# A change to a kernel

A Trainium2 kernel in Tile for eight cores. Each change is traced through the code before it is run; then its result is given, and at the end why.

## The inputs

From the reference program:

~~~python
kernel_name = 'mk_decoder_postln_d1_seqx_r4_93de76'
~~~

The reference program's inputs, by name, type and shape, before any split over the cores:

~~~text
x: bfloat16 [8, 256, 512]
ctx_2048: bfloat16 [8, 256, 512]
L0_attn_Wq: bfloat16 [512, 512]
L0_attn_Wk: bfloat16 [512, 512]
L0_attn_Wv: bfloat16 [512, 512]
L0_attn_Wo: bfloat16 [512, 512]
L0_attn_Wdown: bfloat16 [32, 32]
L0_attn_Wup: bfloat16 [32, 32]
L0_xattn_decay: bfloat16 [1, 16, 1]
L0_ffn_gate_cp: bfloat16 [8134]
L0_ffn_up_cp: bfloat16 [8134]
L0_ffn_down_cp: bfloat16 [8134]
~~~

## The kernel

This version passes the check below.

~~~python
import numpy as np
import ml_dtypes
import concourse.bass as bass
from concourse import mybir
BF = mybir.dt.bfloat16
F32 = mybir.dt.float32
AF = mybir.ActivationFunctionType
OP = mybir.AluOpType
AX = mybir.AxisListType
GROUPS = [list(range(8))]
NC_PTS = 8134
N_W = 1 << 20
STEP = (NC_PTS - 1) / (N_W - 1)
EPS = 1e-5
SC = 2.0 ** -30
RCLAMP = 1e24 * SC
VMAX = float(np.finfo(np.float32).max) / 512 * SC * SC
PAD = 2 + 3 * NC_PTS + 16
def input_shard_spec():
    return {
        "x": (("core_a", "core_b", "hbm"), None, None),
        "ctx_2048": (("core_a", "core_b", "hbm"), None, None),
        "L0_attn_Wq": (("core_a", "core_b"), "hbm"),
        "L0_attn_Wk": (("core_a", "core_b"), "hbm"),
        "L0_attn_Wv": (("core_a", "core_b"), "hbm"),
        "L0_attn_Wo": (("core_a", "core_b"), "hbm"),
    }
def _catmull(f):
    return np.stack([
        0.5 * (-f + 2 * f * f - f ** 3),
        0.5 * (2 - 5 * f * f + 3 * f ** 3),
        0.5 * (f + 4 * f * f - 3 * f ** 3),
        0.5 * (-f * f + f ** 3),
    ])
def _base(r):
    return 1016 * r + (5 * r) // 8 - 2
def _spline_tables():
    p = np.arange(128.0)
    s = (p - 63.5) / 64
    basis = np.stack([s ** 0, s, 2 * s ** 2 - 1, 4 * s ** 3 - 3 * s])
    pinv = np.linalg.pinv(basis.T)
    q = np.arange(8192)
    t0 = 128 * q * STEP
    i0 = np.minimum(np.floor(t0).astype(int), NC_PTS - 2)
    d = t0 - i0
    u = d[None, :] + STEP * p[:, None]
    c0 = np.einsum("kp,jpq->jkq", pinv, _catmull(u))
    c1 = np.einsum("kp,jpq->jkq", pinv, _catmull(u - 1))
    seg0 = np.zeros((5, 4, 8192))
    seg1 = np.zeros((5, 4, 8192))
    seg0[:4] = c0
    seg1[1:] = c1
    high = u >= 1
    first = (d + STEP * 64 < 1) | (i0 >= NC_PTS - 2)
    high[:, i0 >= NC_PTS - 2] = False
    a = np.where(first, seg0, seg1)
    b = np.where(first, seg1 - seg0, seg0 - seg1)
    mask = np.where(first[None], high, ~high)
    table = np.zeros((8, 2, 2, 4, 8, 512), np.float32)
    for r in range(8):
        for half in range(2):
            qq = 1024 * r + 512 * half + np.arange(512)
            t = np.arange(512)
            start = _base(r) + 127 * (4 * half + t // 128) + t % 128
            for o in range(5):
                c = i0[qq] - 1 + o
                live = (np.abs(a[o][:, qq]).sum(0) + np.abs(b[o][:, qq]).sum(0)) > 0
                c = np.clip(c, 0, NC_PTS - 1)
                j = c - start
                assert np.all((j[live] >= 0) & (j[live] < 8)), (r, half, o)
                for kind, co in ((0, a), (1, b)):
                    for k in range(4):
                        tt = t[live]
                        np.add.at(table[r, half, kind, k], (j[live], tt), co[o, k, qq][live])
    table = table.reshape(8, 128, 512)
    lhs = np.zeros((2, 2, 4, 8, 128), np.float32)
    lhs[:] = basis[None, None, :, None, :]
    lhs = lhs.reshape(128, 128).astype(ml_dtypes.bfloat16)
    mask = mask.astype(np.float32).reshape(128, 8, 1024).transpose(1, 0, 2)
    return table.astype(ml_dtypes.bfloat16), lhs, np.ascontiguousarray(mask).astype(np.uint8)
def kernel(tc, ins, outs):
    nc = tc.nc
    PE, DVE, ACT, POOL, SP = nc.tensor, nc.vector, nc.scalar, nc.gpsimd, nc.sync
    x_d = ins["x"]
    ctx_d = ins["ctx_2048"]
    out = outs[0]
    table, basis, mask = _spline_tables()
    bf = ml_dtypes.bfloat16
    tab_d = nc.inline_tensor(table, name="spl_table")
    mask_d = nc.inline_tensor(mask, name="spl_mask")
    cst = np.zeros((128, 136), np.float32)
    cst[:, :128] = np.eye(128)
    cst[:, 128:132] = np.kron(np.eye(4), np.ones((32, 1)))
    cst_d = nc.inline_tensor(cst.astype(bf), name="consts")
    bas = np.zeros((128, 320), np.float32)
    bas[:, :128] = basis.astype(np.float32)
    bas[:8, 128:192] = np.tile(np.eye(8), (1, 8))
    bas[:4, 192:320] = np.kron(np.eye(4), np.ones((1, 32)))
    bas_d = nc.inline_tensor(bas.astype(bf), name="spl_basis")
    pad_d = nc.dram_tensor("cp_pad", [PAD], BF)
    scale = float(1.0 / np.sqrt(32.0))
    from contextlib import ExitStack
    with ExitStack() as top:
        sb = top.enter_context(tc.tile_pool(name="sb", bufs=1))
        psS = top.enter_context(tc.tile_pool(name="psS", bufs=3, space=bass.MemoryType.PSUM))
        psA = top.enter_context(tc.tile_pool(name="psA", bufs=2, space=bass.MemoryType.PSUM))
        def bank(shape, dt=F32):
            return psA.tile(shape, dt, name="a", tag="a")
        def two_banks(shape):
            return psS.tile(shape, F32, name="s", tag="s")
        def evac(eng, o, i):
            if eng is ACT:
                ACT.copy(out=o, in_=i)
            else:
                eng.tensor_copy(out=o, in_=i)
        allQK = sb.tile([128, 8, 2, 2, 128], BF, name="allQK")
        allVO = sb.tile([128, 8, 2, 2, 128], BF, name="allVO")
        allGU = sb.tile([128, 8, 2, 1024], BF, name="allGU")
        allD = sb.tile([128, 8, 1024], BF, name="allD")
        every = [sb.tile([128, 8, 512], BF, name=f"every{t}") for t in range(2)]
        cc = top.enter_context(tc.collective(
            replica_groups=GROUPS, sems=6,
            shared_outs=[allQK[:], allVO[:], allGU[:], allD[:], every[0][:], every[1][:]]))
        wqk = sb.tile([128, 2, 256], BF, name="wqk")
        wvo = sb.tile([128, 2, 256], BF, name="wvo")
        c_sb = sb.tile([128, 136], BF, name="c_sb")
        wds = sb.tile([128, 32], BF, name="wds")
        wus = sb.tile([128, 32], BF, name="wus")
        x_sb = sb.tile([128, 2, 512], BF, name="x_sb")
        ctx_sb = sb.tile([128, 2, 512], BF, name="ctx_sb")
        b_sb = sb.tile([128, 320], BF, name="b_sb")
        spl_l = b_sb[:, 0:128]
        dec = sb.tile([4, 4], BF, name="dec")
        cps = [ins[n] for n in ("L0_ffn_gate_cp", "L0_ffn_up_cp", "L0_ffn_down_cp")]
        ident = c_sb[:, 0:128]
        def stacked(w):
            return bass.AP(w.tensor, w.offset, [[0, 4], [32, 32], [1, 32]])
        wd_d, wu_d = ins["L0_attn_Wdown"], ins["L0_attn_Wup"]
        SP.dma_start(out=wqk[:, 0], in_=ins["L0_attn_Wq"][:, :])
        ACT.dma_start(out=c_sb[:], in_=cst_d[:])
        SP.dma_start(out=wqk[:, 1], in_=ins["L0_attn_Wk"][:, :])
        ACT.dma_start(out=wds[:], in_=stacked(wd_d[:, :]))
        SP.dma_start(out=pad_d[2:2 + NC_PTS], in_=cps[0][:])
        ACT.dma_start(out=pad_d[2 + NC_PTS:2 + 2 * NC_PTS], in_=cps[1][:])
        SP.dma_start(out=wvo[:, 0], in_=ins["L0_attn_Wv"][:, :])
        ACT.dma_start(out=wvo[:, 1], in_=ins["L0_attn_Wo"][:, :])
        SP.dma_start(out=pad_d[2 + 2 * NC_PTS:2 + 3 * NC_PTS], in_=cps[2][:])
        ACT.dma_start(out=wus[:], in_=stacked(wu_d[:, :]))
        SP.dma_start(out=x_sb[:], in_=x_d[0].rearrange("(t p) d -> p t d", p=128))
        ACT.dma_start(out=b_sb[:], in_=bas_d[:])
        with nc.allow_non_contiguous_dma(reason="16 elements"):
            ACT.dma_start(out=dec[:], in_=ins["L0_xattn_decay"].rearrange("a (c h) b -> h (a c b)", h=4))
        SP.dma_start(out=ctx_sb[:], in_=ctx_d[0].rearrange("(t p) d -> p t d", p=128))
        POOL.dma_start(out=pad_d[0:2], in_=cps[0][0:2])
        POOL.dma_start(out=pad_d[2 + 3 * NC_PTS:], in_=cps[0][0:PAD - 2 - 3 * NC_PTS])
        pid = POOL.partition_id()
        tab = sb.tile([128, 512], BF, name="tab")
        POOL.dma_start(out=tab[:], in_=tab_d[bass.ds(pid, 1), :, :].rearrange("a p t -> (a p) t"))
        msk = sb.tile([128, 1024], mybir.dt.uint8, name="msk")
        POOL.dma_start(out=msk[:], in_=mask_d[bass.ds(pid, 1), :, :].rearrange("a p t -> (a p) t"))
        base = pid * 1016 + (pid * 5) // 8
        cpw = sb.tile([8, 3, 1024], BF, name="cpw")
        for m in range(3):
            src0 = pad_d[bass.ds(base + m * NC_PTS, 1)]
            POOL.dma_start(
                out=cpw[:, m, :].rearrange("j (b s) -> j b s", b=8),
                in_=bass.AP(src0.tensor, src0.offset, [[1, 8], [127, 8], [1, 128]]))
        mhalf = sb.tile([128, 1], F32, name="mhalf")
        DVE.memset(mhalf[:], -0.5)
        ones = sb.tile([128, 128], BF, name="ones")
        DVE.memset(ones[:], 1.0)
        negm = sb.tile([128, 2, 4, 128], BF, name="negm")
        DVE.memset(negm[:], 0.0)
        v_aug = sb.tile([128, 2, 16, 33], BF, name="v_aug")
        DVE.memset(v_aug[:, :, :, 32:33], 1.0)
        def block_diag(src, name):
            o = sb.tile([128, 128], BF, name=name)
            DVE.tensor_tensor(out=o[:].rearrange("p (b r) -> p b r", b=4),
                              in0=src[:].rearrange("p (o r) -> p o r", o=1).to_broadcast([128, 4, 32]),
                              in1=c_sb[:, 128:132].rearrange("p (b o) -> p b o", o=1).to_broadcast([128, 4, 32]), op=OP.mult)
            return o
        def fold(w, rhs, dst, eng):
            pw = bank([128, 2, 2, 128])
            for c in range(2):
                for i in range(2):
                    PE.matmul(pw[:, c, i], lhsT=w[:, i, 128 * c:128 * c + 128], rhs=rhs[i], start=True, stop=True)
            evac(eng, dst[:], pw[:])
        bdq = block_diag(wds, "bdq")
        mineQK = sb.tile([128, 2, 2, 128], BF, name="mineQK")
        fold(wqk, (bdq[:], bdq[:]), mineQK, DVE)
        cc.remote_dma_broadcast_einops(allQK[:], mineQK[:], remote_sem=cc.sems[0], repeat="R p c i o -> S p R c i o")
        cc.wait_inc(cc.sems[0], 16, acquire=[allQK[:]])
        bdu = block_diag(wus, "bdu")
        bdv = sb.tile([128, 128], BF, name="bdv")
        bdqT = sb.tile([128, 128], BF, name="bdqT")
        pt = bank([128, 128], BF)
        PE.transpose(pt[:], bdq[:], ident)
        ACT.copy(out=bdqT[:], in_=pt[:])
        pt = bank([128, 128])
        PE.matmul(pt[:], lhsT=bdqT[:], rhs=bdu[:], start=True, stop=True)
        ACT.copy(out=bdv[:], in_=pt[:])
        mineVO = sb.tile([128, 2, 2, 128], BF, name="mineVO")
        fold(wvo, (bdv[:], ident), mineVO, ACT)
        cc.remote_dma_broadcast_einops(allVO[:], mineVO[:], remote_sem=cc.sems[1], repeat="R p c i o -> S p R c i o")
        cc.wait_inc(cc.sems[1], 16, acquire=[allVO[:]])
        def across(W, c, i):
            return W[:].rearrange("p (oc h) c i o -> p oc h c i o", h=2)[:, :, c // 2, c % 2, i]
        mineW = sb.tile([128, 3, 1024], BF, name="mineW")
        rep = b_sb[0:8, 128:192]
        def spline(m):
            prod = sb.tile([128, 512], BF, name="prod", bufs=2)
            pr = bank([128, 512])
            for h in range(2):
                PE.matmul(pr[64 * h:64 * h + 64], lhsT=rep, rhs=cpw[:, m, 512 * h:512 * h + 512], start=True, stop=True,
                          tile_position=(0, 64 * h), skip_group_check=True)
            DVE.tensor_tensor(out=prod[:], in0=pr[:], in1=tab[:], op=OP.mult)
            A = two_banks([128, 2, 512])
            B = two_banks([128, 2, 512])
            for half in range(2):
                for kind, T in ((0, A), (1, B)):
                    lo = 64 * half + 32 * kind
                    PE.matmul(T[:, half], lhsT=spl_l[lo:lo + 32, :], rhs=prod[lo:lo + 32, :],
                              start=True, stop=(kind == 1))
            tmp = sb.tile([128, 2, 512], BF, name="spl_tmp", bufs=2)
            DVE.tensor_tensor(out=tmp[:], in0=B[:], in1=msk[:].rearrange("p (h t) -> p h t", h=2), op=OP.mult)
            for half in range(2):
                PE.matmul(A[:, half], lhsT=ident, rhs=tmp[:, half], start=False, stop=True)
            fl = A[:].rearrange("p h t -> p (h t)")
            w = 4 if m < 2 else 16
            ACT.copy(out=mineW[:, m].rearrange("p (c i) -> p c i", c=w),
                     in_=fl.rearrange("p (i c) -> p c i", c=w))
        def transposed(src):
            pt = bank([128, 4, 256], BF)
            for t in range(2):
                for c in range(4):
                    PE.transpose(pt[:, c, 128 * t:128 * t + 128], src[:, t, 128 * c:128 * c + 128], ident)
            return pt
        xT = sb.tile([128, 4, 256], BF, name="xT")
        pt = transposed(x_sb)
        DVE.tensor_copy(out=xT[:, 0:2], in_=pt[:, 0:2])
        ACT.copy(out=xT[:, 2:4], in_=pt[:, 2:4])
        for m in range(2):
            spline(m)
        cc.remote_dma_broadcast_einops(allGU[:], mineW[:, 0:2], remote_sem=cc.sems[2], repeat="R p m f -> S p R m f")
        cc.wait_inc(cc.sems[2], 16, acquire=[allGU[:]])
        kv = sb.tile([128, 4, 256], F32, name="kv")
        rT = sb.tile([128, 4, 256], BF, name="rT")
        rC = sb.tile([128, 4, 256], BF, name="rC")
        r1 = sb.tile([128, 2, 512], F32, name="r1")
        decf = sb.tile([128, 4], F32, name="decf")
        def scan_in():
            pt = transposed(ctx_sb)
            ACT.activation(out=kv[:], in_=pt[:], func=AF.Square, scale=float(np.sqrt(SC)))
            pdec = bank([128, 4])
            PE.matmul(pdec[:], lhsT=b_sb[0:4, 192:320], rhs=dec[:], start=True, stop=True)
            DVE.tensor_copy(out=decf[:], in_=pdec[:])
        def scan(c):
            DVE.tensor_tensor_scan(out=rT[:, c], data0=decf[:, c:c + 1].to_broadcast([128, 256]), data1=kv[:, c], initial=0.0,
                                   op0=OP.mult, op1=OP.add)
        def scan_out():
            DVE.tensor_scalar(out=rC[:], in0=rT[:], scalar1=-RCLAMP, scalar2=RCLAMP, op0=OP.max, op1=OP.min)
            for t in range(2):
                pr = bank([128, 512], BF)
                for c in range(4):
                    PE.transpose(pr[:, 128 * c:128 * c + 128], rC[:, c, 128 * t:128 * t + 128], ident)
                ACT.activation(out=r1[:, t], in_=pr[:], func=AF.Copy, bias=SC)
        scan_in()
        qk = sb.tile([128, 4, 2, 256], BF, name="qk")
        nmT = sb.tile([128, 2, 4, 128], BF, name="nmT")
        yN = sb.tile([128, 2, 512], BF, name="yN")
        yT = sb.tile([128, 4, 256], BF, name="yT")
        def proj(g, eng):
            pp = bank([128, 2, 256])
            for i in range(2):
                for c in range(4):
                    PE.matmul(pp[:, i], lhsT=allQK[:, 2 * g + c // 2, c % 2, i], rhs=xT[:, c, :],
                              start=(c == 0), stop=(c == 3))
            evac(eng, qk[:, g], pp[:])
        def vproj(t, eng):
            pv = bank([128, 512])
            for c in range(4):
                PE.matmul(pv[:].rearrange("p (r o) -> p r o", r=4), lhsT=xT[:, c, 128 * t:128 * t + 128],
                          rhs=across(allVO, c, 0), start=(c == 0), stop=(c == 3))
            evac(eng, v_aug[:, t, :, 0:32], pv[:].rearrange("p (h e) -> p h e", h=16))
        def scores_max(t, gp, hp):
            s = two_banks([128, 2, 2, 256])
            for j in range(2):
                for hl in range(2):
                    lo, g = 64 * hp + 32 * hl, 2 * gp + j
                    PE.matmul(s[:, hl, j], lhsT=qk[lo:lo + 32, g, 0, 128 * t:128 * t + 128], rhs=qk[lo:lo + 32, g, 1, :],
                              start=True, stop=True)
            nm = negm[:, t, 2 * gp:2 * gp + 2].rearrange("p j (h r) -> p h j r", h=4)[:, 2 * hp:2 * hp + 2, :, 0]
            DVE.tensor_reduce(out=nm, in_=s[:], axis=AX.X, op=OP.max, negate=True)
        def max_T(t, gp):
            pn = bank([128, 2, 128], BF)
            for j in range(2):
                PE.transpose(pn[:, j], negm[:, t, 2 * gp + j], ident)
            DVE.tensor_copy(out=nmT[:, t, 2 * gp:2 * gp + 2], in_=pn[:])
        Ps = {}
        def probs(t, gp, hp):
            st = two_banks([128, 2, 2, 256])
            for j in range(2):
                for kt in range(2):
                    for hl in range(2):
                        lo, g = 64 * hp + 32 * hl, 2 * gp + j
                        PE.matmul(st[:, hl, j, 128 * kt:128 * kt + 128], lhsT=qk[lo:lo + 32, g, 1, 128 * kt:128 * kt + 128],
                                  rhs=qk[lo:lo + 32, g, 0, 128 * t:128 * t + 128], start=True, stop=False)
                    for hl in range(2):
                        lo, g = 64 * hp + 32 * hl, 2 * gp + j
                        PE.matmul(st[:, hl, j, 128 * kt:128 * kt + 128], lhsT=ones[lo:lo + 32, :], rhs=nmT[lo:lo + 32, t, g, :],
                                  start=False, stop=True)
            P = sb.tile([128, 2, 2, 256], BF, name="P", bufs=4)
            ACT.activation(out=P[:], in_=st[:], func=AF.Exp, scale=scale)
            Ps[hp] = P
        def values(t, gp):
            y = bank([128, 8, 33])
            for hp in range(2):
                for j in range(2):
                    for hl in range(2):
                        hh = 4 * j + 2 * hp + hl
                        for kt in range(2):
                            PE.matmul(y[:, hh], lhsT=Ps[hp][:, hl, j, 128 * kt:128 * kt + 128], rhs=v_aug[:, kt, 8 * gp + hh, :],
                                      start=(kt == 0), stop=(kt == 1))
            rc = sb.tile([128, 8, 1], F32, name="rc", bufs=2)
            DVE.reciprocal(out=rc[:], in_=y[:, :, 32:33])
            DVE.tensor_tensor(out=yN[:, t, 256 * gp:256 * gp + 256].rearrange("p (h e) -> p h e", h=8), in0=y[:, :, 0:32],
                              in1=rc[:].to_broadcast([128, 8, 32]), op=OP.mult)
            py = bank([128, 2, 128], BF)
            for j in range(2):
                PE.transpose(py[:, j], yN[:, t, 256 * gp + 128 * j:256 * gp + 128 * j + 128], ident)
            ACT.copy(out=yT[:, 2 * gp:2 * gp + 2, 128 * t:128 * t + 128], in_=py[:])
        x2 = sb.tile([128, 2, 512], BF, name="x2")
        x2T = sb.tile([128, 2, 4, 128], BF, name="x2T")
        def ln_stats(src, name):
            st6 = sb.tile([128, 6], F32, name=name + "s6", bufs=2)
            mv = sb.tile([128, 2], F32, name=name + "mv", bufs=2)
            DVE.bn_stats(out=st6[:], in_=src)
            DVE.bn_aggr(out=mv[:], in_=st6[:])
            return mv
        def rsqrt(src, name):
            rs = sb.tile([128, 1], F32, name=name, bufs=2)
            POOL.tensor_tensor(out=rs[:], in0=src, in1=mhalf[:], op=OP.pow)
            return rs
        def norm12(t):
            po = bank([128, 512])
            PE.matmul(po[:], lhsT=ident, rhs=x_sb[:, t], start=True, stop=False)
            for g in range(4):
                PE.matmul(po[:].rearrange("p (r o) -> p r o", r=4), lhsT=yT[:, g, 128 * t:128 * t + 128],
                          rhs=across(allVO, g, 1), start=False, stop=(g == 3))
            mv1 = ln_stats(po[:], "l1")
            gt = sb.tile([128, 512], BF, name="gt", bufs=2)
            DVE.scalar_tensor_tensor(out=gt[:], in0=po[:], scalar=mv1[:, 0:1], in1=r1[:, t], op0=OP.subtract, op1=OP.mult)
            e1 = sb.tile([128, 4], F32, name="e1", bufs=2)
            DVE.tensor_scalar(out=e1[:, 0:1], in0=mv1[:, 1:2], scalar1=EPS, scalar2=EPS * SC * SC, op0=OP.add, op1=OP.mult)
            DVE.tensor_scalar(out=e1[:, 1:2], in0=mv1[:, 1:2], scalar1=EPS, scalar2=VMAX, op0=OP.add, op1=OP.mult)
            mv2 = ln_stats(gt[:], "l2")
            DVE.tensor_tensor(out=e1[:, 2:3], in0=mv2[:, 1:2], in1=e1[:, 0:1], op=OP.add)
            rs = rsqrt(e1[:, 2:3], "rs2")
            DVE.tensor_tensor(out=e1[:, 3:4], in0=mv2[:, 1:2], in1=e1[:, 1:2], op=OP.is_le)
            rm = sb.tile([128, 1], F32, name="rm", bufs=2)
            DVE.tensor_tensor(out=rm[:], in0=rs[:], in1=e1[:, 3:4], op=OP.mult)
            DVE.tensor_scalar(out=x2[:, t], in0=gt[:], scalar1=mv2[:, 0:1], scalar2=rm[:], op0=OP.subtract, op1=OP.mult)
            pt = bank([128, 4, 128], BF)
            for c in range(4):
                PE.transpose(pt[:, c], x2[:, t, 128 * c:128 * c + 128], ident)
            ACT.copy(out=x2T[:, t], in_=pt[:])
        inter = [sb.tile([128, 16, 128], BF, name=f"inter{t}") for t in range(2)]
        fin = [sb.tile([128, 512], BF, name=f"fin{t}") for t in range(2)]
        def gate_up(t, q4):
            gu = two_banks([128, 2, 4, 128])
            for j in range(4):
                ic = 4 * q4 + j
                for m in range(2):
                    W = allGU[:, ic // 2, m].rearrange("p (c i) -> p c i", c=4)
                    for c in range(4):
                        PE.matmul(gu[:, m, j], lhsT=W[:, c, 128 * (ic % 2):128 * (ic % 2) + 128], rhs=x2T[:, t, c, :],
                                  start=(c == 0), stop=(c == 3))
            si = sb.tile([128, 4, 128], BF, name="si", bufs=3)
            ACT.activation(out=si[:], in_=gu[:, 0], func=AF.Silu)
            DVE.tensor_tensor(out=inter[t][:, 4 * q4:4 * q4 + 4], in0=gu[:, 1], in1=si[:], op=OP.mult)
        def down(pd, t, q4):
            for ic in range(4 * q4, 4 * q4 + 4):
                rhs = allD[:].rearrange("p r (c h) -> p r c h", c=16)[:, :, ic, :]
                PE.matmul(pd[:].rearrange("p (r h) -> p r h", r=8), lhsT=inter[t][:, ic], rhs=rhs, start=False, stop=(ic == 15))
        def ffn(t):
            gate_up(t, 0)
            gate_up(t, 1)
            pd = bank([128, 512])
            PE.matmul(pd[:], lhsT=ident, rhs=x2[:, t], start=True, stop=False)
            down(pd, t, 0)
            gate_up(t, 2)
            down(pd, t, 1)
            gate_up(t, 3)
            down(pd, t, 2)
            down(pd, t, 3)
            return pd
        def finish(t, pd):
            mv = ln_stats(pd[:], "l3")
            e3 = sb.tile([128, 1], F32, name="e3", bufs=2)
            DVE.tensor_scalar(out=e3[:], in0=mv[:, 1:2], scalar1=EPS, scalar2=None, op0=OP.add)
            rs = rsqrt(e3[:], "rs3")
            DVE.tensor_scalar(out=fin[t][:], in0=pd[:], scalar1=mv[:, 0:1], scalar2=rs[:], op0=OP.subtract, op1=OP.mult)
            cc.remote_dma_broadcast_einops(every[t][:], fin[t][:], remote_sem=cc.sems[4 + t], repeat="R p f -> S p R f")
            cc.wait_inc(cc.sems[4 + t], 16, acquire=[every[t][:]])
            SP.dma_start(out=out[:, 128 * t:128 * t + 128, :].rearrange("b p d -> p b d"), in_=every[t][:])
        proj(0, DVE)
        proj(1, ACT)
        scores_max(0, 0, 0)
        scores_max(0, 0, 1)
        max_T(0, 0)
        proj(2, ACT)
        proj(3, ACT)
        vproj(0, ACT)
        vproj(1, ACT)
        steps = [(0, 0), (0, 1), (1, 0), (1, 1)]
        for i, (t, gp) in enumerate(steps):
            for hp in range(2):
                probs(t, gp, hp)
                if i < 3:
                    scores_max(*steps[i + 1], hp)
            if i < 3:
                max_T(*steps[i + 1])
            values(t, gp)
            if i == 0:
                spline(2)
                cc.remote_dma_broadcast_einops(allD[:], mineW[:, 2], remote_sem=cc.sems[3], repeat="R p f -> S p R f")
                cc.wait_inc(cc.sems[3], 16, acquire=[allD[:]])
                for c in range(4):
                    scan(c)
                scan_out()
            if i == 2:
                norm12(0)
        norm12(1)
        pd = ffn(0)
        finish(0, pd)
        pd = ffn(1)
        finish(1, pd)
~~~

## The check

Each version is built for the chip and then run in the instruction-level simulator with its race detector on. The run must end, and the outputs must be finite and agree with the reference within bounds. A version can fail by a data race, a semaphore race, a deadlock, NaN or inf, wrong values, a read of memory that it has not written, or a refusal by the build. The simulator fills memory that was never written with NaN and refuses most reads of bytes that still belong to an earlier tile. Tile gives a tile its slot at its first write; tiles of one tag take their slots in the order in which the code first writes them, while other ready work may be reordered; a deadlock over slots is found when the kernel is built.

## Change 1, to the kernel above

~~~diff
--- before.py
+++ after.py
@@ -88,15 +88,13 @@
     bf = ml_dtypes.bfloat16
     tab_d = nc.inline_tensor(table, name="spl_table")
     mask_d = nc.inline_tensor(mask, name="spl_mask")
-    cst = np.zeros((128, 136), np.float32)
+    cst = np.zeros((128, 452), np.float32)
     cst[:, :128] = np.eye(128)
     cst[:, 128:132] = np.kron(np.eye(4), np.ones((32, 1)))
+    cst[:, 132:260] = basis.astype(np.float32)
+    cst[:8, 260:324] = np.tile(np.eye(8), (1, 8))
+    cst[:4, 324:452] = np.kron(np.eye(4), np.ones((1, 32)))
     cst_d = nc.inline_tensor(cst.astype(bf), name="consts")
-    bas = np.zeros((128, 320), np.float32)
-    bas[:, :128] = basis.astype(np.float32)
-    bas[:8, 128:192] = np.tile(np.eye(8), (1, 8))
-    bas[:4, 192:320] = np.kron(np.eye(4), np.ones((1, 32)))
-    bas_d = nc.inline_tensor(bas.astype(bf), name="spl_basis")
     pad_d = nc.dram_tensor("cp_pad", [PAD], BF)
     scale = float(1.0 / np.sqrt(32.0))
     from contextlib import ExitStack
@@ -115,58 +113,62 @@
                 eng.tensor_copy(out=o, in_=i)
         allQK = sb.tile([128, 8, 2, 2, 128], BF, name="allQK")
         allVO = sb.tile([128, 8, 2, 2, 128], BF, name="allVO")
-        allGU = sb.tile([128, 8, 2, 1024], BF, name="allGU")
+        allGU = [sb.tile([128, 8, 2, 4, 128], BF, name=f"allGU{h}") for h in range(2)]
         allD = sb.tile([128, 8, 1024], BF, name="allD")
         every = [sb.tile([128, 8, 512], BF, name=f"every{t}") for t in range(2)]
         cc = top.enter_context(tc.collective(
-            replica_groups=GROUPS, sems=6,
-            shared_outs=[allQK[:], allVO[:], allGU[:], allD[:], every[0][:], every[1][:]]))
+            replica_groups=GROUPS, sems=7,
+            shared_outs=[allQK[:], allVO[:], allGU[0][:], allGU[1][:], allD[:], every[0][:], every[1][:]]))
+        top.enter_context(tc.manual_schedule())
         wqk = sb.tile([128, 2, 256], BF, name="wqk")
         wvo = sb.tile([128, 2, 256], BF, name="wvo")
-        c_sb = sb.tile([128, 136], BF, name="c_sb")
+        c_sb = sb.tile([128, 452], BF, name="c_sb")
         wds = sb.tile([128, 32], BF, name="wds")
         wus = sb.tile([128, 32], BF, name="wus")
         x_sb = sb.tile([128, 2, 512], BF, name="x_sb")
         ctx_sb = sb.tile([128, 2, 512], BF, name="ctx_sb")
-        b_sb = sb.tile([128, 320], BF, name="b_sb")
-        spl_l = b_sb[:, 0:128]
+        spl_l = c_sb[:, 132:260]
         dec = sb.tile([4, 4], BF, name="dec")
         cps = [ins[n] for n in ("L0_ffn_gate_cp", "L0_ffn_up_cp", "L0_ffn_down_cp")]
         ident = c_sb[:, 0:128]
         def stacked(w):
             return bass.AP(w.tensor, w.offset, [[0, 4], [32, 32], [1, 32]])
         wd_d, wu_d = ins["L0_attn_Wdown"], ins["L0_attn_Wup"]
-        SP.dma_start(out=wqk[:, 0], in_=ins["L0_attn_Wq"][:, :])
-        ACT.dma_start(out=c_sb[:], in_=cst_d[:])
-        SP.dma_start(out=wqk[:, 1], in_=ins["L0_attn_Wk"][:, :])
-        ACT.dma_start(out=wds[:], in_=stacked(wd_d[:, :]))
-        SP.dma_start(out=pad_d[2:2 + NC_PTS], in_=cps[0][:])
-        ACT.dma_start(out=pad_d[2 + NC_PTS:2 + 2 * NC_PTS], in_=cps[1][:])
-        SP.dma_start(out=wvo[:, 0], in_=ins["L0_attn_Wv"][:, :])
-        ACT.dma_start(out=wvo[:, 1], in_=ins["L0_attn_Wo"][:, :])
-        SP.dma_start(out=pad_d[2 + 2 * NC_PTS:2 + 3 * NC_PTS], in_=cps[2][:])
-        ACT.dma_start(out=wus[:], in_=stacked(wu_d[:, :]))
-        SP.dma_start(out=x_sb[:], in_=x_d[0].rearrange("(t p) d -> p t d", p=128))
-        ACT.dma_start(out=b_sb[:], in_=bas_d[:])
-        with nc.allow_non_contiguous_dma(reason="16 elements"):
-            ACT.dma_start(out=dec[:], in_=ins["L0_xattn_decay"].rearrange("a (c h) b -> h (a c b)", h=4))
-        SP.dma_start(out=ctx_sb[:], in_=ctx_d[0].rearrange("(t p) d -> p t d", p=128))
         POOL.dma_start(out=pad_d[0:2], in_=cps[0][0:2])
         POOL.dma_start(out=pad_d[2 + 3 * NC_PTS:], in_=cps[0][0:PAD - 2 - 3 * NC_PTS])
         pid = POOL.partition_id()
+        pid_sp = SP.partition_id()
         tab = sb.tile([128, 512], BF, name="tab")
+        msk = sb.tile([128, 1024], mybir.dt.uint8, name="msk")
+        cpw = sb.tile([8, 3, 1024], BF, name="cpw")
+        def windows(eng, p, m):
+            src0 = pad_d[bass.ds(p * 1016 + (p * 5) // 8 + m * NC_PTS, 1)]
+            eng.dma_start(out=cpw[:, m, :].rearrange("j (b s) -> j b s", b=8),
+                          in_=bass.AP(src0.tensor, src0.offset, [[1, 8], [127, 8], [1, 128]]))
+        def pad_copy(eng, m):
+            eng.dma_start(out=pad_d[2 + m * NC_PTS:2 + (m + 1) * NC_PTS], in_=cps[m][:])
+        pad_copy(SP, 0)
+        ACT.dma_start(out=c_sb[:], in_=cst_d[:])
+        pad_copy(SP, 1)
+        ACT.dma_start(out=wqk[:, 0], in_=ins["L0_attn_Wq"][:, :])
+        ACT.dma_start(out=wds[:], in_=stacked(wd_d[:, :]))
+        SP.dma_start(out=wqk[:, 1], in_=ins["L0_attn_Wk"][:, :])
+        SP.dma_start(out=x_sb[:], in_=x_d[0].rearrange("(t p) d -> p t d", p=128))
+        ACT.dma_start(out=wus[:], in_=stacked(wu_d[:, :]))
         POOL.dma_start(out=tab[:], in_=tab_d[bass.ds(pid, 1), :, :].rearrange("a p t -> (a p) t"))
-        msk = sb.tile([128, 1024], mybir.dt.uint8, name="msk")
         POOL.dma_start(out=msk[:], in_=mask_d[bass.ds(pid, 1), :, :].rearrange("a p t -> (a p) t"))
-        base = pid * 1016 + (pid * 5) // 8
-        cpw = sb.tile([8, 3, 1024], BF, name="cpw")
-        for m in range(3):
-            src0 = pad_d[bass.ds(base + m * NC_PTS, 1)]
-            POOL.dma_start(
-                out=cpw[:, m, :].rearrange("j (b s) -> j b s", b=8),
-                in_=bass.AP(src0.tensor, src0.offset, [[1, 8], [127, 8], [1, 128]]))
+        windows(SP, pid_sp, 0)
+        windows(SP, pid_sp, 1)
+        ACT.dma_start(out=wvo[:, 0], in_=ins["L0_attn_Wv"][:, :])
+        ACT.dma_start(out=wvo[:, 1], in_=ins["L0_attn_Wo"][:, :])
+        with nc.allow_non_contiguous_dma(reason="16 elements"):
+            ACT.dma_start(out=dec[:], in_=ins["L0_xattn_decay"].rearrange("a (c h) b -> h (a c b)", h=4))
+        pad_copy(ACT, 2)
+        SP.dma_start(out=ctx_sb[:], in_=ctx_d[0].rearrange("(t p) d -> p t d", p=128))
         mhalf = sb.tile([128, 1], F32, name="mhalf")
+        junk = sb.tile([128, 2], F32, name="junk")
         DVE.memset(mhalf[:], -0.5)
+        ACT.activation(out=junk[:, 0:1], in_=mhalf[:], func=AF.Exp)
         ones = sb.tile([128, 128], BF, name="ones")
         DVE.memset(ones[:], 1.0)
         negm = sb.tile([128, 2, 4, 128], BF, name="negm")
@@ -205,30 +207,37 @@
         cc.wait_inc(cc.sems[1], 16, acquire=[allVO[:]])
         def across(W, c, i):
             return W[:].rearrange("p (oc h) c i o -> p oc h c i o", h=2)[:, :, c // 2, c % 2, i]
-        mineW = sb.tile([128, 3, 1024], BF, name="mineW")
-        rep = b_sb[0:8, 128:192]
-        def spline(m):
-            prod = sb.tile([128, 512], BF, name="prod", bufs=2)
+        mineGU = sb.tile([128, 2, 2, 4, 128], BF, name="mineGU")
+        mineD = sb.tile([128, 16, 64], BF, name="mineD")
+        rep = c_sb[0:8, 260:324]
+        prods = {}
+        def spline_in(m):
+            prods[m] = sb.tile([128, 512], BF, name="prod", bufs=3)
             pr = bank([128, 512])
             for h in range(2):
                 PE.matmul(pr[64 * h:64 * h + 64], lhsT=rep, rhs=cpw[:, m, 512 * h:512 * h + 512], start=True, stop=True,
                           tile_position=(0, 64 * h), skip_group_check=True)
-            DVE.tensor_tensor(out=prod[:], in0=pr[:], in1=tab[:], op=OP.mult)
-            A = two_banks([128, 2, 512])
-            B = two_banks([128, 2, 512])
-            for half in range(2):
-                for kind, T in ((0, A), (1, B)):
-                    lo = 64 * half + 32 * kind
-                    PE.matmul(T[:, half], lhsT=spl_l[lo:lo + 32, :], rhs=prod[lo:lo + 32, :],
-                              start=True, stop=(kind == 1))
-            tmp = sb.tile([128, 2, 512], BF, name="spl_tmp", bufs=2)
-            DVE.tensor_tensor(out=tmp[:], in0=B[:], in1=msk[:].rearrange("p (h t) -> p h t", h=2), op=OP.mult)
-            for half in range(2):
-                PE.matmul(A[:, half], lhsT=ident, rhs=tmp[:, half], start=False, stop=True)
-            fl = A[:].rearrange("p h t -> p (h t)")
-            w = 4 if m < 2 else 16
-            ACT.copy(out=mineW[:, m].rearrange("p (c i) -> p c i", c=w),
-                     in_=fl.rearrange("p (i c) -> p c i", c=w))
+            DVE.tensor_tensor(out=prods[m][:], in0=pr[:], in1=tab[:], op=OP.mult)
+        def spline(m, half):
+            AB = two_banks([128, 2, 512])
+            for kind in range(2):
+                lo = 64 * half + 32 * kind
+                PE.matmul(AB[:, kind], lhsT=spl_l[lo:lo + 32, :], rhs=prods[m][lo:lo + 32, :], start=True, stop=(kind == 1))
+            tmp = sb.tile([128, 512], BF, name="spl_tmp", bufs=3)
+            DVE.tensor_tensor(out=tmp[:], in0=AB[:, 1], in1=msk[:, 512 * half:512 * half + 512], op=OP.mult)
+            PE.matmul(AB[:, 0], lhsT=ident, rhs=tmp[:], start=False, stop=True)
+            if m < 2:
+                ACT.copy(out=mineGU[:, half, m], in_=AB[:, 0].rearrange("p (i c) -> p c i", c=4))
+            else:
+                ACT.copy(out=mineD[:, :, 32 * half:32 * half + 32], in_=AB[:, 0].rearrange("p (i c) -> p c i", c=16))
+        def send_gu(half):
+            cc.remote_dma_broadcast_einops(allGU[half][:], mineGU[:, half], remote_sem=cc.sems[2 + half],
+                                           repeat="R p m c i -> S p R m c i")
+            cc.wait_inc(cc.sems[2 + half], 16, acquire=[allGU[half][:]])
+        def send_d():
+            cc.remote_dma_broadcast_einops(allD[:].rearrange("p r (c h) -> p r c h", c=16), mineD[:], remote_sem=cc.sems[4],
+                                           repeat="R p c h -> S p R c h")
+            cc.wait_inc(cc.sems[4], 16, acquire=[allD[:]])
         def transposed(src):
             pt = bank([128, 4, 256], BF)
             for t in range(2):
@@ -239,10 +248,6 @@
         pt = transposed(x_sb)
         DVE.tensor_copy(out=xT[:, 0:2], in_=pt[:, 0:2])
         ACT.copy(out=xT[:, 2:4], in_=pt[:, 2:4])
-        for m in range(2):
-            spline(m)
-        cc.remote_dma_broadcast_einops(allGU[:], mineW[:, 0:2], remote_sem=cc.sems[2], repeat="R p m f -> S p R m f")
-        cc.wait_inc(cc.sems[2], 16, acquire=[allGU[:]])
         kv = sb.tile([128, 4, 256], F32, name="kv")
         rT = sb.tile([128, 4, 256], BF, name="rT")
         rC = sb.tile([128, 4, 256], BF, name="rC")
@@ -252,7 +257,7 @@
             pt = transposed(ctx_sb)
             ACT.activation(out=kv[:], in_=pt[:], func=AF.Square, scale=float(np.sqrt(SC)))
             pdec = bank([128, 4])
-            PE.matmul(pdec[:], lhsT=b_sb[0:4, 192:320], rhs=dec[:], start=True, stop=True)
+            PE.matmul(pdec[:], lhsT=c_sb[0:4, 324:452], rhs=dec[:], start=True, stop=True)
             DVE.tensor_copy(out=decf[:], in_=pdec[:])
         def scan(c):
             DVE.tensor_tensor_scan(out=rT[:, c], data0=decf[:, c:c + 1].to_broadcast([128, 256]), data1=kv[:, c], initial=0.0,
@@ -264,7 +269,6 @@
                 for c in range(4):
                     PE.transpose(pr[:, 128 * c:128 * c + 128], rC[:, c, 128 * t:128 * t + 128], ident)
                 ACT.activation(out=r1[:, t], in_=pr[:], func=AF.Copy, bias=SC)
-        scan_in()
         qk = sb.tile([128, 4, 2, 256], BF, name="qk")
         nmT = sb.tile([128, 2, 4, 128], BF, name="nmT")
         yN = sb.tile([128, 2, 512], BF, name="yN")
@@ -297,6 +301,7 @@
                 PE.transpose(pn[:, j], negm[:, t, 2 * gp + j], ident)
             DVE.tensor_copy(out=nmT[:, t, 2 * gp:2 * gp + 2], in_=pn[:])
         Ps = {}
+        ys = {}
         def probs(t, gp, hp):
             st = two_banks([128, 2, 2, 256])
             for j in range(2):
@@ -309,22 +314,25 @@
                         lo, g = 64 * hp + 32 * hl, 2 * gp + j
                         PE.matmul(st[:, hl, j, 128 * kt:128 * kt + 128], lhsT=ones[lo:lo + 32, :], rhs=nmT[lo:lo + 32, t, g, :],
                                   start=False, stop=True)
-            P = sb.tile([128, 2, 2, 256], BF, name="P", bufs=4)
+            P = sb.tile([128, 2, 2, 256], BF, name="P", bufs=6)
             ACT.activation(out=P[:], in_=st[:], func=AF.Exp, scale=scale)
-            Ps[hp] = P
+            Ps[t, gp, hp] = P
         def values(t, gp):
-            y = bank([128, 8, 33])
+            y = ys[t, gp] = bank([128, 8, 33])
             for hp in range(2):
                 for j in range(2):
                     for hl in range(2):
                         hh = 4 * j + 2 * hp + hl
                         for kt in range(2):
-                            PE.matmul(y[:, hh], lhsT=Ps[hp][:, hl, j, 128 * kt:128 * kt + 128], rhs=v_aug[:, kt, 8 * gp + hh, :],
+                            PE.matmul(y[:, hh], lhsT=Ps[t, gp, hp][:, hl, j, 128 * kt:128 * kt + 128], rhs=v_aug[:, kt, 8 * gp + hh, :],
                                       start=(kt == 0), stop=(kt == 1))
+        def normalise(t, gp):
+            y = ys[t, gp]
             rc = sb.tile([128, 8, 1], F32, name="rc", bufs=2)
             DVE.reciprocal(out=rc[:], in_=y[:, :, 32:33])
             DVE.tensor_tensor(out=yN[:, t, 256 * gp:256 * gp + 256].rearrange("p (h e) -> p h e", h=8), in0=y[:, :, 0:32],
                               in1=rc[:].to_broadcast([128, 8, 32]), op=OP.mult)
+        def values_T(t, gp):
             py = bank([128, 2, 128], BF)
             for j in range(2):
                 PE.transpose(py[:, j], yN[:, t, 256 * gp + 128 * j:256 * gp + 128 * j + 128], ident)
@@ -341,12 +349,15 @@
             rs = sb.tile([128, 1], F32, name=name, bufs=2)
             POOL.tensor_tensor(out=rs[:], in0=src, in1=mhalf[:], op=OP.pow)
             return rs
-        def norm12(t):
-            po = bank([128, 512])
+        pos = {}
+        def out_proj(t):
+            po = pos[t] = bank([128, 512])
             PE.matmul(po[:], lhsT=ident, rhs=x_sb[:, t], start=True, stop=False)
             for g in range(4):
                 PE.matmul(po[:].rearrange("p (r o) -> p r o", r=4), lhsT=yT[:, g, 128 * t:128 * t + 128],
                           rhs=across(allVO, g, 1), start=False, stop=(g == 3))
+        def norm1(t):
+            po = pos[t]
             mv1 = ln_stats(po[:], "l1")
             gt = sb.tile([128, 512], BF, name="gt", bufs=2)
             DVE.scalar_tensor_tensor(out=gt[:], in0=po[:], scalar=mv1[:, 0:1], in1=r1[:, t], op0=OP.subtract, op1=OP.mult)
@@ -354,12 +365,17 @@
             DVE.tensor_scalar(out=e1[:, 0:1], in0=mv1[:, 1:2], scalar1=EPS, scalar2=EPS * SC * SC, op0=OP.add, op1=OP.mult)
             DVE.tensor_scalar(out=e1[:, 1:2], in0=mv1[:, 1:2], scalar1=EPS, scalar2=VMAX, op0=OP.add, op1=OP.mult)
             mv2 = ln_stats(gt[:], "l2")
+            return gt, e1, mv2
+        def norm2(t, gt, e1, mv2):
             DVE.tensor_tensor(out=e1[:, 2:3], in0=mv2[:, 1:2], in1=e1[:, 0:1], op=OP.add)
             rs = rsqrt(e1[:, 2:3], "rs2")
             DVE.tensor_tensor(out=e1[:, 3:4], in0=mv2[:, 1:2], in1=e1[:, 1:2], op=OP.is_le)
+            return gt, e1, mv2, rs
+        def norm2_end(t, gt, e1, mv2, rs):
             rm = sb.tile([128, 1], F32, name="rm", bufs=2)
             DVE.tensor_tensor(out=rm[:], in0=rs[:], in1=e1[:, 3:4], op=OP.mult)
             DVE.tensor_scalar(out=x2[:, t], in0=gt[:], scalar1=mv2[:, 0:1], scalar2=rm[:], op0=OP.subtract, op1=OP.mult)
+        def x2_T(t):
             pt = bank([128, 4, 128], BF)
             for c in range(4):
                 PE.transpose(pt[:, c], x2[:, t, 128 * c:128 * c + 128], ident)
@@ -369,30 +385,21 @@
         def gate_up(t, q4):
             gu = two_banks([128, 2, 4, 128])
             for j in range(4):
-                ic = 4 * q4 + j
+                r, half = (4 * q4 + j) % 8, q4 // 2
                 for m in range(2):
-                    W = allGU[:, ic // 2, m].rearrange("p (c i) -> p c i", c=4)
                     for c in range(4):
-                        PE.matmul(gu[:, m, j], lhsT=W[:, c, 128 * (ic % 2):128 * (ic % 2) + 128], rhs=x2T[:, t, c, :],
-                                  start=(c == 0), stop=(c == 3))
+                        PE.matmul(gu[:, m, j], lhsT=allGU[half][:, r, m, c], rhs=x2T[:, t, c, :], start=(c == 0), stop=(c == 3))
             si = sb.tile([128, 4, 128], BF, name="si", bufs=3)
             ACT.activation(out=si[:], in_=gu[:, 0], func=AF.Silu)
             DVE.tensor_tensor(out=inter[t][:, 4 * q4:4 * q4 + 4], in0=gu[:, 1], in1=si[:], op=OP.mult)
         def down(pd, t, q4):
-            for ic in range(4 * q4, 4 * q4 + 4):
+            for k in range(4 * q4, 4 * q4 + 4):
+                ic = 2 * (k % 8) + k // 8
                 rhs = allD[:].rearrange("p r (c h) -> p r c h", c=16)[:, :, ic, :]
-                PE.matmul(pd[:].rearrange("p (r h) -> p r h", r=8), lhsT=inter[t][:, ic], rhs=rhs, start=False, stop=(ic == 15))
-        def ffn(t):
-            gate_up(t, 0)
-            gate_up(t, 1)
+                PE.matmul(pd[:].rearrange("p (r h) -> p r h", r=8), lhsT=inter[t][:, k], rhs=rhs, start=False, stop=(k == 15))
+        def start_down(t):
             pd = bank([128, 512])
             PE.matmul(pd[:], lhsT=ident, rhs=x2[:, t], start=True, stop=False)
-            down(pd, t, 0)
-            gate_up(t, 2)
-            down(pd, t, 1)
-            gate_up(t, 3)
-            down(pd, t, 2)
-            down(pd, t, 3)
             return pd
         def finish(t, pd):
             mv = ln_stats(pd[:], "l3")
@@ -400,38 +407,95 @@
             DVE.tensor_scalar(out=e3[:], in0=mv[:, 1:2], scalar1=EPS, scalar2=None, op0=OP.add)
             rs = rsqrt(e3[:], "rs3")
             DVE.tensor_scalar(out=fin[t][:], in0=pd[:], scalar1=mv[:, 0:1], scalar2=rs[:], op0=OP.subtract, op1=OP.mult)
-            cc.remote_dma_broadcast_einops(every[t][:], fin[t][:], remote_sem=cc.sems[4 + t], repeat="R p f -> S p R f")
-            cc.wait_inc(cc.sems[4 + t], 16, acquire=[every[t][:]])
+            cc.remote_dma_broadcast_einops(every[t][:], fin[t][:], remote_sem=cc.sems[5 + t], repeat="R p f -> S p R f")
+            cc.wait_inc(cc.sems[5 + t], 16, acquire=[every[t][:]])
             SP.dma_start(out=out[:, 128 * t:128 * t + 128, :].rearrange("b p d -> p b d"), in_=every[t][:])
+        pt = transposed(x_sb)
+        DVE.tensor_copy(out=xT[:, 0:2], in_=pt[:, 0:2])
+        ACT.copy(out=xT[:, 2:4], in_=pt[:, 2:4])
+        for m in range(2):
+            spline_in(m)
+        for half in range(2):
+            for m in range(2):
+                spline(m, half)
+            send_gu(half)
+        windows(POOL, pid, 2)
+        scan_in()
+        steps = [(0, 0), (0, 1), (1, 0), (1, 1)]
         proj(0, DVE)
         proj(1, ACT)
         scores_max(0, 0, 0)
         scores_max(0, 0, 1)
-        max_T(0, 0)
         proj(2, ACT)
         proj(3, ACT)
+        scan(0)
+        max_T(0, 0)
+        probs(0, 0, 0)
+        scores_max(0, 1, 0)
+        probs(0, 0, 1)
+        scores_max(0, 1, 1)
         vproj(0, ACT)
         vproj(1, ACT)
-        steps = [(0, 0), (0, 1), (1, 0), (1, 1)]
-        for i, (t, gp) in enumerate(steps):
-            for hp in range(2):
-                probs(t, gp, hp)
-                if i < 3:
-                    scores_max(*steps[i + 1], hp)
-            if i < 3:
-                max_T(*steps[i + 1])
-            values(t, gp)
-            if i == 0:
-                spline(2)
-                cc.remote_dma_broadcast_einops(allD[:], mineW[:, 2], remote_sem=cc.sems[3], repeat="R p f -> S p R f")
-                cc.wait_inc(cc.sems[3], 16, acquire=[allD[:]])
-                for c in range(4):
-                    scan(c)
-                scan_out()
-            if i == 2:
-                norm12(0)
-        norm12(1)
-        pd = ffn(0)
+        scan(1)
+        max_T(0, 1)
+        values(0, 0)
+        normalise(0, 0)
+        probs(0, 1, 0)
+        scores_max(1, 0, 0)
+        probs(0, 1, 1)
+        values_T(0, 0)
+        scan(2)
+        scores_max(1, 0, 1)
+        scan(3)
+        scan_out()
+        values(0, 1)
+        normalise(0, 1)
+        max_T(1, 0)
+        values_T(0, 1)
+        probs(1, 0, 0)
+        out_proj(0)
+        scores_max(1, 1, 0)
+        probs(1, 0, 1)
+        n = norm1(0)
+        scores_max(1, 1, 1)
+        n = norm2(0, *n)
+        values(1, 0)
+        normalise(1, 0)
+        norm2_end(0, *n)
+        max_T(1, 1)
+        values_T(1, 0)
+        x2_T(0)
+        probs(1, 1, 0)
+        probs(1, 1, 1)
+        spline_in(2)
+        for half in range(2):
+            spline(2, half)
+        send_d()
+        ACT.activation(out=junk[:, 1:2], in_=mhalf[:], func=AF.Silu)
+        gate_up(0, 0)
+        values(1, 1)
+        normalise(1, 1)
+        values_T(1, 1)
+        gate_up(0, 1)
+        out_proj(1)
+        n = norm1(1)
+        n = norm2(1, *n)
+        norm2_end(1, *n)
+        gate_up(0, 2)
+        gate_up(0, 3)
+        pd = start_down(0)
+        down(pd, 0, 0)
+        x2_T(1)
+        for q4 in range(1, 4):
+            down(pd, 0, q4)
+        gate_up(1, 0)
         finish(0, pd)
-        pd = ffn(1)
+        gate_up(1, 1)
+        pd = start_down(1)
+        down(pd, 1, 0)
+        gate_up(1, 2)
+        down(pd, 1, 1)
+        gate_up(1, 3)
+        down(pd, 1, 2)
+        down(pd, 1, 3)
         finish(1, pd)
~~~

### Trace

1. The diff in order.
   - Constants: `bas` moves into `cst`, 452 columns: basis 132:260, replication 260:324, decay 324:452.
   - Collective: `allGU` becomes two tiles and `sems=7`; `tc.manual_schedule()` is entered.
   - Loads: DMAs are reordered over SP, ACT and POOL. `windows(SP, pid_sp, 0/1)` reads `pad_d` early, `pad_copy(ACT, 2)` comes later, and `junk` is added.
   - Spline: split into `spline_in(m)` and `spline(m, half)`, one two-bank tile `AB`, with `mineGU`, `mineD`, `send_gu` and `send_d`.
   - Attention and norm: `values`, `normalise`, `values_T`, `out_proj`, `norm1`, `norm2`, `norm2_end` and `x2_T` are split; `P` gets 6 buffers.
   - FFN: new chunk numbering in `gate_up` and `down`; `start_down`.
   - Tail: sems 5 and 6 for `every`, and a hand-written order.

2. Constants. The host slices 132:260, 260:324 and 324:452 meet end to end at 452. `spl_l = c_sb[:, 132:260]`, `rep = c_sb[0:8, 260:324]` and `c_sb[0:4, 324:452]` read the same ranges, all filled by `ACT.dma_start(out=c_sb[:], in_=cst_d[:])`. Names and shapes agree.

3. Semaphores. `send_gu(half)` uses 2 and 3, `send_d` uses 4, and `finish(t)` uses 5 and 6; QK and VO keep 0 and 1. That is seven distinct indices for `sems=7`, each waited once at 16. No two sends share one.

4. `AB` in PSUM. [128, 2, 512] fp32 is 4 KiB, two banks. Kind 0 starts in `AB[:, 0]` with `stop=False`, kind 1 starts and stops in `AB[:, 1]`, then the identity matmul adds to `AB[:, 0]` with `start=False`. The Trainium skill's PSUM page says a first matmul clears bits only over its own 2 KiB bank, so kind 1 leaves kind 0's bits set. The accumulation holds.

5. Gate/up numbering. A half holds 512 flat values; `(i c)` with c=4 gives i = 0..127. Half h of core r is therefore inner block 2r + h. `gate_up(t, 0)`: k = 0..3, r = 0..3, half 0. `gate_up(t, 2)`: k = 8..11, r = 0..3, half 1. In `down`, `ic = 2 * (k % 8) + k // 8`: k=0 gives 0, k=7 gives 14, k=8 gives 1, k=15 gives 15. This is 2r + h each time, and `inter` is indexed by k on both sides. For `mineD`, c=16 gives 32 values per half, placed at `32 * half`. The mapping agrees.

6. Slots under the written order. Could a bank tile be first written before the tile two back has its last read?
   - `po` of `out_proj(0)` is last read in `norm1(0)`; only `two_banks` tiles come between.
   - `y` tiles are read by `normalise` at once.
   - `pd` for t=0 lives across `x2_T(1)`, one other bank; `start_down(1)` comes after `finish(0, pd)`.
   - The `two_banks` tiles are consumed inside their own functions.
   - `P` number 7, (1,1,0), comes after `values(0, 0)`, which read number 1.

   Program order is itself a valid execution, so no slot cycle appears.

7. Duplicate transposition. `transposed(x_sb)` and its copies to `xT` appear twice. The second writes identical values before `proj`. It costs time only.

8. `junk`. ACT reads `mhalf` after `DVE.memset(mhalf[:], -0.5)` and writes columns 0 and 1; nobody reads them. Exp and Silu of -0.5 are finite.

9. `pad_d` layout. NC_PTS = 8134. Elements 0:2 come from POOL; 2:8136 are `cps[0]`; 8136:16270 are `cps[1]`; 16270:24404 are `cps[2]`; 24404:24420 are the POOL tail. In the old code all copies preceded every window. In the new code the order is `pad_copy(SP, 0)`, `pad_copy(SP, 1)`, `windows(SP, pid_sp, 0)`, `windows(SP, pid_sp, 1)`, then `pad_copy(ACT, 2)`. Does a window of m=1 stay within `cps[1]`?

10. Span of a window. The pattern `[[1, 8], [127, 8], [1, 128]]` reaches offset 7 + 889 + 127 = 1023. The start is `p * 1016 + (p * 5) // 8 + m * NC_PTS`.
    - Core 0, m=0: 0..1023, which needs `pad_d[0:2]`; written earlier.
    - Core 3, m=1: 3048 + 1 + 8134 = 11183, ending 12206; inside `cps[1]`.
    - Core 7, m=0: 7112 + 4 = 7116, ending 8139; elements 8136..8139 belong to `cps[1]`, already copied by SP in program order.
    - Core 7, m=1: 7116 + 8134 = 15250, ending 16273; elements 16270..16273 belong to `cps[2]`.
    - Core 7, m=2: 23384 to 24407; tail written, and `windows(POOL, pid, 2)` is late enough.

11. Who has written 16270..16273 at that time? Only `pad_copy(ACT, 2)` writes there, and it stands after `windows(SP, pid_sp, 1)` in the code. Tile derives dependencies from that order, so the read is treated as preceding the copy: the copy is a write after a read, not a source for it. `pad_d` is an internal `nc.dram_tensor` with no other writer of these bytes, so core 7 reads four elements never written.

12. Are those elements harmless because the table ignores them? Offset at least 1020 with b=7 needs j + s at least 131: s=127 with j=4..7, s=126 with j=5..7, s=125 with j=6,7, s=124 with j=7. They land in columns 1020..1023 of `cpw[:, 1]`. `PE.matmul(pr[64 * h:...], lhsT=rep, rhs=cpw[...])` sums over all eight rows, so 0 times NaN spoils every output row in those columns; `tab` zeros do not remove NaN either. Core 7's up weights turn NaN and are broadcast in `send_gu(1)`. Nothing masks the read.

13. Forecast. Steps 2 to 8 close. Steps 9 to 12 give a failure that is certain under the written dependency order: on core 7 the m=1 window takes in four `pad_d` elements before `pad_copy(ACT, 2)` fills them. The NaN downstream is its consequence, and a race would be the reading only if the window and copy were left unordered. The first fault expected is the read of unwritten memory.

Verdict before the run: it reads memory that it has not written, or goes out of bounds (chance of passing: 6 in 100).

### Result

The version produced NaN or inf.

~~~text
concourse.bass_interp.WorkerFailure: Worker process crashed during simulation: 8 (exit code 1)
Worker 8 raised bass_rust.NonfiniteError: cp_pad has 10 nan elements, 0.1220703125%
~~~

## Why change 1 failed

Another version passed the same check. Against the failing version:

~~~diff
--- before.py
+++ after.py
@@ -150,6 +150,7 @@
         pad_copy(SP, 0)
         ACT.dma_start(out=c_sb[:], in_=cst_d[:])
         pad_copy(SP, 1)
+        pad_copy(ACT, 2)
         ACT.dma_start(out=wqk[:, 0], in_=ins["L0_attn_Wq"][:, :])
         ACT.dma_start(out=wds[:], in_=stacked(wd_d[:, :]))
         SP.dma_start(out=wqk[:, 1], in_=ins["L0_attn_Wk"][:, :])
@@ -163,7 +164,6 @@
         ACT.dma_start(out=wvo[:, 1], in_=ins["L0_attn_Wo"][:, :])
         with nc.allow_non_contiguous_dma(reason="16 elements"):
             ACT.dma_start(out=dec[:], in_=ins["L0_xattn_decay"].rearrange("a (c h) b -> h (a c b)", h=4))
-        pad_copy(ACT, 2)
         SP.dma_start(out=ctx_sb[:], in_=ctx_d[0].rearrange("(t p) d -> p t d", p=128))
         mhalf = sb.tile([128, 1], F32, name="mhalf")
         junk = sb.tile([128, 2], F32, name="junk")
~~~

`pad_copy(ACT, 2)` is written after `windows(SP, pid_sp, 1)`. For core 7 that window starts at 7116 + 8134 = 15250 and its last offset is 7 + 889 + 127 = 1023, so it ends at 16273. `cps[1]` fills `pad_d` only through 16269; elements 16270..16273 belong to `cps[2]`. Tile takes dependencies from code order, so the late copy becomes a write after the read, and the window meets unwritten bytes.

The message fits exactly. A window names 8 * 8 * 128 = 8192 elements, and 10 of 8192 is 0.1220703125%. The four offsets 1020..1023 occur 4 + 3 + 2 + 1 = 10 times at b = 7. The message names only `cp_pad` and worker 8, but no other window fits: the m=0 window ends at 8139 at the latest, inside what the two SP copies have filled, and the m=2 window is written after `pad_copy(ACT, 2)` and the POOL tail.

The rule comes from code and message: every byte a DMA reads from an internal `nc.dram_tensor` such as `pad_d` needs an earlier write in code order. Both repair hunks are one move of `pad_copy(ACT, 2)` ahead of the windows. That cures the order; the original kernel had it because all three copies preceded the `cpw` loop.

The four elements are points 8134..8137 of curve 1, beyond the last point 8133. `np.clip(c, 0, NC_PTS - 1)` gives them zero weight in `table`, so finite leftovers change nothing; NaN leftovers would spread (not run). On a chip nothing printed shows harm.

The trace in hindsight. Steps 10 to 12 decided it: the m=1 window of core 7 ends at 16273, four elements past `cps[1]`, and the only writer of those elements stands later in the code. Recounting step 12's list of j and s gives 4 + 3 + 2 + 1 = 10, the very count in the message, which the trace did not total. Steps 1 to 12 hold. Step 13 and the verdict found the right fault but gave it the wrong class: memory never written is filled with NaN, so the check reported NaN at the read of `cp_pad` itself, not only downstream, and not as a read of unwritten memory. The result bears out step 11: the bytes had no earlier writer. The spread through `rep`, `tab` and `send_gu(1)` in step 12 was not run, since the simulator stopped on `cp_pad` itself. The pass of the other version agrees with the closures in steps 2 to 8, whose lines it shares.

To carry over. When loads from a packed DRAM buffer are moved ahead of some of the copies that fill it, compute the last element each load touches on the highest core, and check that the copy owning that element stands earlier in the code.
